# A change to a kernel

A Trainium2 kernel in raw Bass. Each change is traced through the code before it is run; then its result is given, and at the end why.

## The inputs

The reference program's inputs, by name, type and shape:

~~~text
L0_attn_x: float32 [2, 1024, 256]
L0_attn_W_qkv: float32 [8192, 256]
L0_attn_W_z: float32 [4096, 256]
L0_attn_W_b: float32 [32, 256]
L0_attn_W_a: float32 [32, 256]
L0_attn_W_out: float32 [256, 4096]
L0_attn_conv_w: float32 [8192, 4]
L0_attn_dt_bias: float32 [32]
L0_attn_A_log: float32 [32]
L0_attn_norm_w: float32 [128]
L0_ffn_gate_w: float32 [256, 64]
L0_ffn_bias: float32 [64]
L0_ffn_w_gate: float32 [64, 256, 96]
L0_ffn_w_up: float32 [64, 256, 96]
L0_ffn_w_down: float32 [64, 96, 256]
L0_ffn_ws_gate: float32 [256, 96]
L0_ffn_ws_up: float32 [256, 96]
L0_ffn_ws_down: float32 [96, 256]
~~~

## The kernel

This version passes the check below. Parts that the changes do not touch are left out, as marked.

~~~python
from contextlib import ExitStack
import concourse.bass as bass
from concourse import mybir
ALU = mybir.AluOpType
ACT = mybir.ActivationFunctionType
AX = mybir.AxisListType
F32 = mybir.dt.float32
F16 = mybir.dt.float16
U32 = mybir.dt.uint32
P = 128
B, S, H = 2, 1024, 256
KT = H // P
D = 128
NK = 16
NV = 2 * NK
C = 64
NC = S // C
# ... lines 18 to 25 left out
E = 64
TOP = 6
EG, KG = 8, 4
F = 96
CAP = 48
ROUTE_SCALE = 2.5
NTAB = 4
TOKENS = B * S
# ... lines 34 to 39 left out
def sems(ctx, nc, names):
    return {n: ctx.enter_context(nc.semaphore(n)) for n in names.split()}
def at_start(count):
    return isinstance(count, int) and count == 0
def in_register(eng, count):
    if not isinstance(count, int):
        eng.compute_val(count)
    return count
def u_half(u):
    return slice(u * C, (u + 1) * C)
class LayerNorm:
    def __init__(self, ctx, nc, name):
# ... lines 52 to 59 left out
        self.s = sems(ctx, nc, " ".join(f"{name}_{x}" for x in "averaged centred squared inverted done".split()))
# ... lines 61 to 63 left out
    def vector(self, eng, src, dst, before_group=None):
        v = self.nc.vector
        for g in range(GROUPS):
# ... lines 67 to 69 left out
            v.tensor_reduce(self.total[:, a], src[:, a], AX.X, ALU.add).then_inc(self.sem("averaged"), 1)
            eng.wait_ge(self.sem("averaged"), 2 * g + 1)
            v.tensor_scalar(self.mean[:, a], self.total[:, a], -1.0 / H, None, ALU.mult).then_inc(self.sem("averaged"), 1)
            eng.wait_ge(self.sem("averaged"), 2 * g + 2)
            v.tensor_tensor(dst[:, a], src[:, a], self.mean[:, a].unsqueeze(2).broadcast_to([P, GC, H]),
                            ALU.add).then_inc(self.sem("centred"), 1)
        for g in range(GROUPS):
            a = slice(g * GC, (g + 1) * GC)
            eng.wait_ge(self.sem("inverted"), 2 * g + 3)
            v.tensor_tensor(dst[:, a], dst[:, a], self.inv[:, a].unsqueeze(2).broadcast_to([P, GC, H]),
                            ALU.mult).then_inc(self.sem("done"), 1)
    def scalar(self, eng, dst):
        a = self.nc.scalar
        for g in range(GROUPS):
            eng.wait_ge(self.sem("centred"), g + 1)
            for c in range(g * GC, (g + 1) * GC):
                if c:
                    eng.wait_ge(self.sem("squared"), c)
                a.activation(self.squares[:], dst[:, c], ACT.Square, accum_out=self.sumsq[:, c:c + 1]).then_inc(self.sem("squared"), 1)
    def gpsimd(self, eng):
        p = self.nc.gpsimd
        p.memset(self.minus_half[:], -0.5).then_inc(self.sem("inverted"), 1)
        for g in range(GROUPS):
            a = slice(g * GC, (g + 1) * GC)
            eng.wait_ge(self.sem("squared"), (g + 1) * GC)
            p.tensor_scalar(self.var[:, a], self.sumsq[:, a], 1.0 / H, EPS_LN, ALU.mult, ALU.add).then_inc(self.sem("inverted"), 1)
            eng.wait_ge(self.sem("inverted"), 2 * g + 2)
            p.tensor_tensor(self.inv[:, a], self.var[:, a], self.minus_half[:], ALU.pow).then_inc(self.sem("inverted"), 1)
def setup(nc, io, k):
    with ExitStack() as ctx:
        def sb(name, shape, dt=F32):
            return ctx.enter_context(nc.sbuf_tensor(name, shape, dt))
        ps = [ctx.enter_context(nc.psum_tensor(f"setup_bank{i}", [P, 512], F32)) for i in range(6)]
# ... lines 103 to 114 left out
        s = sems(ctx, nc, """x_in weights_in tables_zeroed masks_cleared masks_ready turned x_copied ba_done summed row_turned
            pre_ready gate_exp gate_log gate_step gates_done hc_done sums_out rows_copied rows_exp rows_out cols_in col_exp col_step
            cols_done""")
        flat = lambda ap: ap.rearrange("p c h -> p (c h)")
        block = ctx.enter_context(nc.Block())
        @block.sync
        def _(sp):
            for b in range(B):
                sp.dma_start(k.x_tok[b * C:(b + 1) * C], io["x"][b].rearrange("(c i) h -> i c h", i=C)).then_inc(s["x_in"], 16)
            for dst, src in ((w_ba[:], io["w_ba"]), (dt_row[:], io["dt_bias"].partition_broadcast(P)),
                             (a_row[:], io["A_log"].partition_broadcast(P)), (k.half_norm_w[:], io["norm_w"])):
                sp.dma_start(dst, src).then_inc(s["weights_in"], 16)
# ... lines 127 to 132 left out
            for src, dst in ((g_hc, g_col), (beta_hc, beta_col), (last_hc, last_col)):
                for u in range(2):
                    for b in range(B):
                        sp.dma_start(dst[u_half(u), b], src[u_half(b), u].rearrange("p j c -> p (j c)")).then_inc(s["cols_in"], 16)
            sp.wait_ge(s["rows_exp"], 1)
            sp.wait_ge(s["rows_copied"], 4)
            for src, dst in ((gT, k.g_rows), (eT, k.e_rows)):
                for b in range(B):
                    sp.dma_start(dst[0:NK].rearrange("j u r b t -> (j u) r b t")[:, :, b],
                                 src[:, b].rearrange("h (r t) -> h r t", r=NB)).then_inc(s["rows_out"], 16)
                sp.dma_start(dst[NK].rearrange("u r b t -> u (r b t)"), zeros[:]).then_inc(s["rows_out"], 16)
            sp.wait_ge(s["rows_out"], 16 * 6)
            sp.wait_ge(s["tables_zeroed"], 16 * NTAB * ZPARTS)
        @block.gpsimd
        def _(pool):
# ... lines 148 to 161 left out
            g_.affine_select(out=k.ident[:], in_=k.ident[:], compare_op=ALU.not_equal, fill=1.0, base=0,
                             pattern=[[-1, P]], channel_multiplier=1)
            g_.affine_select(out=tri[:], in_=tri[:], compare_op=ALU.is_ge, fill=0.0, base=0,
                             pattern=[[1, P]], channel_multiplier=-1).then_inc(s["masks_cleared"], 1)
            steps = 2
            for u in range(2):
                h = u_half(u)
                for make in (lambda: g_.memset(halves[h, h], 1.0),
                             lambda: g_.affine_select(out=k.ident_half[h], in_=k.ident_half[h], compare_op=ALU.not_equal, fill=1.0,
                                                      base=0, pattern=[[-1, C]], channel_multiplier=1),
                             lambda: g_.affine_select(out=k.mask_l[h], in_=k.mask_l[h], compare_op=ALU.is_gt, fill=NEG, base=0,
                                                      pattern=[[-1, C]], channel_multiplier=1),
                             lambda: g_.affine_select(out=k.mask_u[h], in_=k.mask_u[h], compare_op=ALU.is_ge, fill=NEG, base=0,
                                                      pattern=[[1, C]], channel_multiplier=-1)):
# ... lines 176 to 183 left out
        def _(dve):
# ... lines 185 to 189 left out
            for i in range(2):
                a8 = slice(i * 8, (i + 1) * 8)
                v.tensor_tensor(pre[:, a8], ps[2 + i][:].rearrange("p (c h) -> p c h", c=8)[:, :, NV:],
                                dt_row[:].unsqueeze(1).broadcast_to([P, 8, NV]), ALU.add).then_inc(s["gate_step"], 1)
# ... lines 194 to 204 left out
            v.tensor_tensor(g[:], soft[:], neg_a[:].unsqueeze(1).broadcast_to([P, NC, NV]), ALU.mult).then_inc(s["gates_done"], 1)
            dve.wait_ge(s["summed"], 1)
            v.tensor_copy(flat(g_sum[:]), ps[4][:]).then_inc(s["sums_out"], 1)
            v.tensor_copy(flat(g_last[:]), ps[5][:]).then_inc(s["sums_out"], 1)
# ... lines 209 to 215 left out
            for i in range(4):
                v.tensor_copy(gT[:, :, i * 4 * C:(i + 1) * 4 * C].rearrange("h b (c i) -> h c b i", i=C),
                              ps[i][0:NV].rearrange("h (c b i) -> h c b i", c=4, b=B)).then_inc(s["rows_copied"], 1)
# ... lines 219 to 228 left out
        def _(act):
            a = nc.scalar
            ln.scalar(act, xn)
            for c in range(NC):
                act.wait_ge(s["turned"], c + 1)
                a.copy(k.xT[:, :, c], ps[c % 2][:, 0:KT * P].rearrange("p (k b i) -> p k b i", k=KT, b=B)).then_inc(s["x_copied"], 1)
# ... lines 235 to 239 left out
            a.activation(soft[:], g[:], ACT.Ln, bias=k.ones_col[:]).then_inc(s["gate_log"], 1)
            for i in range(2):
                a8 = slice(i * 8, (i + 1) * 8)
                last = a.activation(beta[:, a8], ps[2 + i][:].rearrange("p (c h) -> p c h", c=8)[:, :, 0:NV], ACT.Sigmoid)
            last.then_inc(s["gate_exp"], 1)
# ... lines 245 to 251 left out
        def _(pe):
            pe.wait_ge(s["masks_ready"], 1)
            for c in range(NC):
# ... lines 255 to 259 left out
                mm.then_inc(s["turned"], 1)
# ... lines 261 to 269 left out
            nc.tensor.matmul(ps[5][:], halves[:], flat(g[:]), start=True, stop=True).then_inc(s["summed"], 1)
# ... lines 271 to 275 left out
def delta_rule(nc, io, k, pairs):
    with ExitStack() as ctx:
        def sb(name, shape, dt=F32):
            return ctx.enter_context(nc.sbuf_tensor(name, shape, dt))
# ... lines 280 to 323 left out
        s = sems(ctx, nc, """w_in w_z_in conv_w_in w_out_in g_in e_in started
# ... lines 325 to 339 left out
        def _(sp):
            def load_projection(pair):
                src = io["w_proj"][bass.ds(pair, 1)].rearrange("o p k t c -> (o p) k t c")
                sp.dma_start(w_proj[:], src[:, :, 0:Z_]).then_inc(s["w_in"], 16)
                sp.dma_start(conv_w[:], io["conv_w"][bass.ds(pair, 1)].rearrange("o p t w -> (o p) t w")).then_inc(s["conv_w_in"], 16)
            def load_w_z(pair):
                src = io["w_proj"][bass.ds(pair, 1)].rearrange("o p k t c -> (o p) k t c")
                sp.dma_start(w_z[:], src[:, :, Z_:]).then_inc(s["w_z_in"], 16)
            def load_w_out(pair):
                sp.dma_start(w_out[:], io["w_out"][bass.ds(pair, 1)].rearrange("o p u h -> (o p) u h")).then_inc(s["w_out_in"], 16)
            def load_g(pair, rr):
                for u in range(2):
                    src = k.g_rows[bass.ds(pair, 1), u, bass.ds(rr, 1)].rearrange("o q b t -> (o q) (b t)")
                    sp.dma_start(g_blk[u_half(u)], src.broadcast_to([C, B * BLK])).then_inc(s["g_in"], 16)
            def load_e(pair, rr):
                for u in range(2):
                    src = k.e_rows[bass.ds(pair, 1), u, bass.ds(rr, 1)].rearrange("o q b t -> (o q) (b t)")
                    sp.dma_start(e_blk[:, u], src.broadcast_to([P, B * BLK])).then_inc(s["e_in"], 16)
# ... lines 358 to 367 left out
            def body(pair, rr, n):
                ahead = lambda by: (pair, rr + by) if rr_is_low(rr, by) else (pair + 1, rr + by - NB)
                if isinstance(rr, int) and rr == NB - 2:
                    sp.wait_ge(s["projected_v"], n + 2)
                    sp.wait_ge(s["conv_steps"], 12 * n + 24)
                    load_projection(pair + 1)
                if isinstance(rr, int) and rr == NB - 1:
                    sp.wait_ge(s["projected_z"], n + 1)
                    load_w_z(pair + 1)
                sp.wait_ge(s["qg_ready"], n + 2)
                load_e(*ahead(2))
                sp.wait_ge(s["diffed"], n + 3)
                load_g(*ahead(3))
                if isinstance(rr, int) and rr == NB - 1:
                    sp.wait_ge(s["y_projected"], 2 * n + 2)
                    load_w_out(pair + 1)
# ... lines 384 to 394 left out
        def _(pe):
            te = nc.tensor
# ... lines 397 to 421 left out
            def turn(m, q, p):
                pe.wait_ge(s["kqv_ready"], 2 * m + 2)
                for b in range(B):
                    te.transpose(bank[2][:, b * P:(b + 1) * P], kkq[:, q, b, p, 0:2].rearrange("p u i -> p (u i)"), k.ident[:])
                    mm = te.transpose(bank[2][:, (2 + b) * P:(3 + b) * P], vs[:, b, p].rearrange("p u i -> p (u i)"), k.ident[:])
                mm.then_inc(s["turned"], 1)
# ... lines 428 to 540 left out
            def body(pair, rr, n, odd, crossing, last):
# ... lines 542 to 590 left out
        def _(act):
# ... lines 592 to 620 left out
            def token_major(m, q, p):
                act.wait_ge(s["turned"], 2 * m + p + 1)
# ... lines 623 to 629 left out
            def take_u(m):
                act.wait_ge(s["u_turned"], m + 1)
                a.copy(UL[:, 0, :, 0], bank[4][:].rearrange("p (b x) -> p b x", b=2 * B)[:, :, 0:C]).then_inc(s["u_out"], 1)
# ... lines 633 to 642 left out
            def take_values(st):
                act.wait_ge(s["vt_done"], st + 1)
                a.copy(vt[:].rearrange("p b d -> p (b d)"), bank[7][:, 0:B * D]).then_inc(s["vt_out"], 1)
# ... lines 646 to 675 left out
            def body(pair, rr, n, odd, crossing, last):
                m, q, st = n + 1, 1 - odd, 2 * n
                token_major(m, q, 0)
                take_u(m)
                take_values(st)
                take_ul(m, 1)
                core_squares(st)
                if crossing and not last:
                    act.wait_ge(s["conv_w_in"], 16 * (pair + 2))
                take_raw(n + 2, 0)
                take_ul(m, 2)
                token_major(m, q, 1)
                core_scaled(st)
                take_ul(m, 3)
                tanh_conv(n + 2, 0)
                take_ul(m, 4)
                take_raw(n + 2, 1)
                take_values(st + 1)
                take_ul(m, 5)
                square_kq(n + 2, odd)
                core_squares(st + 1)
                core_scaled(st + 1)
                tanh_conv(n + 2, 1)
                tanh_z(n + 1)
                decays(n + 2)
            per_pair(act, body)
        @block.vector
        def _(dve):
# ... lines 704 to 711 left out
            def silu(m, i, q):
# ... lines 713 to 720 left out
                else:
                    if not at_start(m):
                        dve.wait_ge(s["turned"], 2 * m)
# ... lines 724 to 778 left out
            def add_y(st, chunk):
                dve.wait_ge(s["y_projected"], st + 1)
                y = k.y_sum[:, bass.ds(chunk, 1)].rearrange("p o h -> p (o h)")
                v.tensor_tensor(y, bank[2][:, 0:H], y, ALU.add).then_inc(s["y_added"], 1)
# ... lines 783 to 801 left out
            def body(pair, rr, n, odd, crossing, last):
                m, q, st, slot = n + 1, 1 - odd, 2 * n, 2 * odd
                make_r(st, slot)
                make_l(m, q)
                take_p(m, 2, q)
                convolve(n + 2, 0)
                convolve(n + 2, 1)
                update(st, False)
                take_p(m, 3, q)
                make_r(st + 1, slot + 1)
                silu(n + 2, 0, odd)
                take_p(m, 4, q)
                gate(st, odd, 0)
                convolve(n + 2, 2)
                take_p(m, 5, q)
                convolve(n + 2, 3)
                update(st + 1, last)
                add_y(st, 2 * rr)
                take_ssq(n + 2)
                gate(st + 1, odd, 1)
                take_p(m, 6, q)
                silu(n + 2, 1, odd)
                silu_z(n + 1, q)
                add_y(st + 1, 2 * rr + 1)
            per_pair(dve, body)
        @block.gpsimd
        def _(pool):
# ... lines 829 to 863 left out
            def scales(m, q):
# ... lines 865 to 878 left out
                scaled, loaded = in_register(pool, m + 1), in_register(pool, 32 * m + 32)
                ready()
                pool.wait_ge(s["q_steps"], scaled)
                pool.wait_ge(s["e_in"], loaded)
# ... lines 883 to 885 left out
            def decay_queries(m, q):
                pool.wait_ge(s["e_in"], 32 * m + 32)
                if not isinstance(m, int):
# ... lines 889 to 894 left out
            def first_product(m):
                pool.wait_ge(s["p_out"], 5 * m + 1)
                pool.wait_ge(s["u_out"], m + 1)
                mm = g.tensor_tensor(prod[:, 0], UL[:, 0, :, 0], k.ident_half[:].unsqueeze(1).broadcast_to([P, 2 * B, C]), ALU.add)
                mm.then_inc(s["p1_ready"], 1)
            def decay_state(st, n, slot):
# ... lines 901 to 903 left out
                g.tensor_tensor(f(state_d), f(state), s_dec[:, slot].rearrange("p b u -> p (b u)").unsqueeze(2).broadcast_to([P, 2 * B, D]),
                                ALU.mult).then_inc(s["s_decayed"], 1)
            def rms_factor(st, slot):
                pool.wait_ge(s["squares_out"], 2 * st + 2)
                g.tensor_tensor(core_ms[:], core_ss[:], q_scale2[:, slot], ALU.mult).then_inc(s["f_steps"], 1)
                first = in_register(pool, 3 * st + 1)
# ... lines 910 to 930 left out
            def body(pair, rr, n, odd, crossing, last):
                m, q, st, slot = n + 1, 1 - odd, 2 * n, 2 * odd
                decay_state(st, n, slot)
                decay_queries(m, q)
                history(n + 2, crossing and not last)
                first_product(m)
                gate_differences(n + 2)
                rms_factor(st, slot)
                decay_state(st + 1, n, slot + 1)
                rms_factor(st + 1, slot + 1)
                norms(n + 2)
                scales(n + 2, odd)
            per_pair(pool, body)
class Kept:
    def __init__(self, ctx, nc):
        def sb(name, shape):
            return ctx.enter_context(nc.sbuf_tensor(name, shape, F32))
        self.x_tok = sb("x_tok", [P, NC, H])
        self.y_sum = sb("y_sum", [P, NC, H])
        self.xT = sb("xT", [P, KT, NC, B, C])
        self.ident = sb("ident", [P, P])
        self.ident_half = sb("ident_half", [P, C])
        self.ones_col = sb("ones_col", [P, 1])
# ... lines 954 to 962 left out
        self.token_rows = nc.dram_tensor("token_rows", (TOKENS, H + E), F32, kind="Internal").ap()
        self.tables = [nc.dram_tensor(f"table{t}", (TOKENS + CAP, H), F32, kind="Internal").ap() for t in range(NTAB)]
        self.slots = ctx.enter_context(nc.sbuf_tensor("slots", [CAP, E, 2], U32))
        self.g_rows = nc.dram_tensor("g_rows", (NK + 1, 2, NB, B, BLK), F32, kind="Internal").ap()
        self.e_rows = nc.dram_tensor("e_rows", (NK + 1, 2, NB, B, BLK), F32, kind="Internal").ap()
def by_token(rows):
    return rows[0:TOKENS].rearrange("(b c i) h -> b i c h", b=B, i=C)
def route(nc, io, k):
    with ExitStack() as ctx:
        def sb(name, shape, dt=F32):
            return ctx.enter_context(nc.sbuf_tensor(name, shape, dt))
        ps = [ctx.enter_context(nc.psum_tensor(f"route_bank{i}", [P, 512], F32)) for i in range(8)]
        rows = sb("rows", [P, NC, H + E])
        hn, weights = rows[:, :, 0:H], rows[:, :, H:]
        gate_w = sb("gate_w", [P, KT, E])
        bias = sb("bias", [P, E])
        per_expert = [P, NC, E]
        scores, biased, a_, b_, c_, sel, pos = (sb(n, per_expert) for n in ("scores", "biased", "work_a", "work_b", "work_c", "sel", "pos"))
        sel16 = sb("sel16", per_expert, F16)
        per_group = [P, NC, EG]
        m1, m2, cnt, gscore, rank = (sb(n, per_group) for n in ("m1", "m2", "cnt", "gscore", "rank"))
        before = sb("before", [P, EG, EG])
        resets = sb("resets", per_expert)
        top8 = sb("top8", [P, NC, 8])
# ... lines 987 to 1003 stand in the diff
        block = ctx.enter_context(nc.Block())
        @block.sync
# ... lines 1006 to 1015 stand in the diff
            g = nc.gpsimd
            done = [0]
            def one(ins):
                ins.then_inc(s["consts"], 1)
                done[0] += 1
                pool.wait_ge(s["consts"], done[0])
            one(g.memset(tri16[:], 1.0))
            one(g.affine_select(out=tri16[:], in_=tri16[:], compare_op=ALU.is_gt, fill=0.0, base=0, pattern=[[1, P]],
                                channel_multiplier=-1))
# ... lines 1025 to 1027 left out
            one(g.memset(halves16[C:P, C:P], 1.0))
            one(g.memset(cross16[:], 0.0))
            one(g.memset(cross16[0:C, C:P], 1.0))
            one(g.memset(before[:], 1.0))
            one(g.affine_select(out=before[:], in_=before[:], compare_op=ALU.is_gt, fill=0.0, base=0, pattern=[[1, EG], [-1, EG]],
# ... lines 1033 to 1039 stand in the diff
            one(g.tensor_copy(token16[:], token_no[:]))
            one(g.iota(spare[:], pattern=[[0, 1]], base=TOKENS, channel_multiplier=1, allow_small_or_imprecise_dtypes=True))
            g.memset(earlier[:, 0:1], 0.0).then_inc(s["consts_ready"], 1)
            ln1.gpsimd(pool)
            ln2.gpsimd(pool)
        @block.scalar
        def _(act):
            a = nc.scalar
            ln1.scalar(act, hn)
            ln2.scalar(act, hn)
            for c in range(NC):
                act.wait_ge(s["turned"], c + 1)
                a.copy(k.xT[:, :, c], ps[c % 2][:, 0:KT * P].rearrange("p (k b i) -> p k b i", k=KT, b=B)).then_inc(s["copied"], 1)
            act.wait_ge(s["logits"], 1)
# ... lines 1054 to 1059 stand in the diff
            for c in range(NC):
                if c >= 2:
                    pe.wait_ge(s["copied"], c - 1)
                pe.wait_ge(ln2.sem("done"), c // GC + 1)
                for kt in range(KT):
# ... lines 1065 to 1076 stand in the diff
                r16 = rows_of(sel16[:])[:, i * 512:(i + 1) * 512]
                te.matmul(ps[4 + i][:], tri16[:], r16, start=True, stop=True)
                te.matmul(ps[6 + i][:], halves16[:], r16, start=True, stop=True)
            for c in range(NC):
                mm = te.matmul(ps[0][:, 0:E], cross16[:], sel16[:, c], start=(c == 0), stop=(c == NC - 1))
            mm.then_inc(s["counted"], 1)
# ... lines 1083 to 1096 stand in the diff
            done = [0]
            def one(ins):
# ... lines 1099 to 1111 stand in the diff
            gflat = lambda ap: ap.rearrange("p c g -> p (c g)")
            over = lambda ap: gflat(ap).unsqueeze(2).broadcast_to(wide)
            one(v.tensor_reduce(gflat(m1[:]), by_group(biased[:]), AX.X, ALU.max))
            one(v.tensor_tensor(by_group(a_[:]), by_group(biased[:]), over(m1[:]), ALU.is_equal))
            one(v.tensor_reduce(gflat(cnt[:]), by_group(a_[:]), AX.X, ALU.add))
            one(v.scalar_tensor_tensor(out=rows_of(b_[:]), in0=rows_of(a_[:]), scalar=NEG, in1=rows_of(biased[:]), op0=ALU.mult, op1=ALU.add))
            one(v.tensor_reduce(gflat(m2[:]), by_group(b_[:]), AX.X, ALU.max))
            one(v.tensor_scalar(cnt[:], cnt[:], 2.0, -2.0 * NEG, ALU.is_ge, ALU.mult))
            one(v.tensor_scalar(cnt[:], cnt[:], NEG, None, ALU.add))
# ... lines 1121 to 1126 stand in the diff
            one(v.tensor_tensor(as_pairs(a_[:]), other, own, ALU.is_gt))
            one(v.tensor_tensor(as_pairs(b_[:]), other, own, ALU.is_equal))
            one(v.tensor_tensor(b_[:], b_[:], before[:].rearrange("p g h -> p (g h)").unsqueeze(1).broadcast_to(per_expert), ALU.mult))
# ... lines 1130 to 1139 stand in the diff
            one(v.tensor_reduce(above[:], a_[:], AX.X, ALU.add))
            one(v.tensor_tensor_scan(rows_of(c_[:]), rows_of(resets[:]), rows_of(b_[:]), 0.0, ALU.mult, ALU.add))
            one(v.tensor_tensor(c_[:], c_[:], above[:].unsqueeze(2).broadcast_to(per_expert), ALU.add))
            one(v.scalar_tensor_tensor(out=rows_of(b_[:]), in0=rows_of(c_[:]), scalar=float(TOP), in1=rows_of(b_[:]), op0=ALU.is_le, op1=ALU.mult))
# ... lines 1144 to 1149 stand in the diff
            v.tensor_scalar(weights, c_[:], ROUTE_SCALE, None, ALU.mult).then_inc(s["rows_ready"], 1)
            dve.wait_ge(s["counted"], 1)
            one(v.tensor_copy(earlier[:, 0], ps[0][:, 0:E]))
            for c in range(NC):
                one(v.tensor_tensor(earlier[:, c + 1], ps[6 + c // 8][:, (c % 8) * E:(c % 8 + 1) * E], earlier[:, c], ALU.add))
            for i in range(2):
                a8 = slice(i * 8, (i + 1) * 8)
                mm = v.tensor_tensor(pos[:, a8], ps[4 + i][:].rearrange("p (c e) -> p c e", e=E), earlier[:, a8], ALU.add)
                one(mm)
            one(v.tensor_scalar(b_[:], sel[:], -2.0 * CAP, 2.0 * CAP, ALU.mult, ALU.add))
            v.tensor_tensor(place16[:], pos[:], b_[:], ALU.add).then_inc(s["ranks_ready"], 1)
            dve.wait_ge(s["ranks_ready"], 1)
# ... lines 1162 to 1174 stand in the diff
            one(v.scalar_tensor_tensor(out=k.slots[:, :, 1], in0=found[:], scalar=-1.0, in1=empty[:], op0=ALU.add, op1=ALU.add))
def experts(nc, io, k):
    with ExitStack() as ctx:
# ... lines 1178 to 1205 stand in the diff
                    sp.dma_start(w_in[:, h, t], io["w_gate_up"][bass.ds(q * NTAB + t, 1)].rearrange("o p g k f -> (o p) g k f")).then_inc(s[f"w_in_{h}"], 16)
# ... lines 1207 to 1291 stand in the diff
                        i = (g * NTAB + t) * CAP
                        for kt in range(KT):
# ... lines 1294 to 1317 stand in the diff
                act.wait_ge(s["upped"], q + 1)
                a.activation(act_g[:], ps[2 + h][0:F, 0:NTAB * CAP], ACT.Silu).then_inc(s["silued"], 1)
            per_four(act, body)
# ... lines 1321 to 1340 stand in the diff
            return ctx.enter_context(nc.sbuf_tensor(name, shape, dt))
        part = [sb(f"part{t}", [P, NC, H]) for t in range(NTAB)]
        ln = LayerNorm(ctx, nc, "ln_out")
        s = sems(ctx, nc, "paired sums out_ready stored " + " ".join(f"parts_in_{g}" for g in range(GROUPS)))
# ... lines 1345 to 1347 left out
        def _(sp):
            for g, a in enumerate(groups):
                for t in range(NTAB):
                    for b in range(B):
                        sp.dma_start(part[t][u_half(b), a], by_token(k.tables[t])[b][:, a]).then_inc(s[f"parts_in_{g}"], 16)
            for g, a in enumerate(groups):
# ... lines 1354 to 1358 left out
        def _(pool):
            for g, a in enumerate(groups):
                pool.wait_ge(s[f"parts_in_{g}"], 16 * B * NTAB)
# ... lines 1362 to 1367 left out
        def _(dve):
            v = nc.vector
            def add_parts(g):
                a = groups[g]
                dve.wait_ge(s[f"parts_in_{g}"], 16 * B * NTAB)
                v.tensor_tensor(part[1][:, a], part[1][:, a], part[0][:, a], ALU.add).then_inc(s["sums"], 1)
                dve.wait_ge(s["paired"], g + 1)
                v.tensor_tensor(k.y_sum[:, a], k.y_sum[:, a], part[2][:, a], ALU.add).then_inc(s["sums"], 1)
                dve.wait_ge(s["sums"], 3 * g + 2)
                v.tensor_tensor(k.y_sum[:, a], k.y_sum[:, a], part[1][:, a], ALU.add).then_inc(s["sums"], 1)
                dve.wait_ge(s["sums"], 3 * g + 3)
            ln.vector(dve, k.y_sum, part[0], add_parts)
            for g, a in enumerate(groups):
                dve.wait_ge(ln.sem("done"), g + 1)
                v.tensor_tensor(part[0][:, a], part[0][:, a], k.x_tok[:, a], ALU.add).then_inc(s["out_ready"], 1)
def build(nc, io, out):
    with ExitStack() as ctx:
        k = Kept(ctx, nc)
        setup(nc, io, k)
        delta_rule(nc, io, k, NK)
        route(nc, io, k)
        experts(nc, io, k)
        combine(nc, io, k, out)
def laid_out(v):
# ... lines 1392 to 1399 left out
    for pair in [*range(NK), NK - 1]:
        rows, first = tiles_of(pair)
        w_proj.append(np.stack([w[a:a + D] for w, a in zip(rows, first)]).reshape(NT, D, KT, P).transpose(3, 2, 0, 1))
        conv_w.append(np.stack([v["L0_attn_conv_w"][a:a + D] for a in first[:4]], axis=1))
        w_out.append(v["L0_attn_W_out"][:, 2 * pair * D:(2 * pair + 2) * D].reshape(H, 2, D).transpose(2, 1, 0))
    kfirst = lambda w: w.reshape(KT, P, w.shape[-1]).transpose(1, 0, 2)
    gate_up = np.stack([v["L0_ffn_w_gate"], v["L0_ffn_w_up"]], axis=1)
    return {
        "x": v["L0_attn_x"], "w_proj": np.stack(w_proj), "conv_w": np.stack(conv_w), "w_out": np.stack(w_out),
        "w_ba": np.concatenate([v["L0_attn_W_b"], v["L0_attn_W_a"]]).reshape(2 * NV, KT, P).transpose(2, 1, 0),
        "dt_bias": v["L0_attn_dt_bias"], "A_log": v["L0_attn_A_log"], "norm_w": v["L0_attn_norm_w"].reshape(D, 1),
        "gate_w": kfirst(v["L0_ffn_gate_w"]), "bias": v["L0_ffn_bias"],
        "w_gate_up": gate_up.reshape(E, 2, KT, P, F).transpose(0, 3, 1, 2, 4), "w_down": v["L0_ffn_w_down"],
        "ws_gate": kfirst(v["L0_ffn_ws_gate"]), "ws_up": kfirst(v["L0_ffn_ws_up"]), "ws_down": v["L0_ffn_ws_down"],
    }
def kernel(**inputs):
# ... lines 1416 to 1419 left out
    arrays, io = {}, {}
    for name, a in laid_out({n: np.asarray(a) for n, a in inputs.items()}).items():
        arrays[f"in_{name}"] = np.ascontiguousarray(a)
        io[name] = nc.dram_tensor(f"in_{name}", a.shape, mybir.dt.from_np(a.dtype), kind="ExternalInput").ap()
    out = nc.dram_tensor("out", (B, S, H), F32, kind="ExternalOutput").ap()
    build(nc, io, out)
    got = run_bass_kernel_spmd(nc, [arrays], core_ids=[0])
    return got.results[0]["out"]
~~~

## The check

Each version is built for the chip and then run in the instruction-level simulator with its race detector on. The run must end, and the outputs must be finite and agree with the reference within bounds. A version can fail by a data race, a semaphore race, a deadlock, NaN or inf, wrong values, a read of memory that it has not written, or a refusal by the build. The simulator fills memory that was never written with NaN and refuses most reads of bytes that still belong to an earlier tile.

## Change 1, to the kernel above

~~~diff
--- before.py
+++ after.py
@@ -987,17 +987,21 @@
         above, wsum, winv = sb("above", [P, NC]), sb("wsum", [P, NC]), sb("winv", [P, NC])
         earlier = sb("earlier", [P, NC + 1, E])
         tri16, halves16, cross16 = (sb(n, [P, P], F16) for n in ("tri16", "halves16", "cross16"))
-        slot_no = sb("slot_no", [P, CAP], F16)
+        slot_no = sb("slot_no", [P, CAP, E], F16)
         place16 = sb("place16", per_expert, F16)
-        onehot = sb("onehot", [P, 2, E, CAP], F16)
+        onehot = sb("onehot", [P, 2, CAP, E], F16)
         token_no = sb("token_no", [P, NC])
         token16 = sb("token16", [P, NC], F16)
-        found_row = sb("found_row", [1, E * CAP])
+        found_row = sb("found_row", [1, CAP * E])
         found = sb("found", [CAP, E])
         empty, spare = sb("empty", [CAP, E]), sb("spare", [CAP, 1])
+        wsg, wsu, wsd = sb("wsg", [P, KT, F]), sb("wsu", [P, KT, F]), sb("wsd", [F, H])
+        sh_g = sb("sh_g", [F, 512])
+        sh_h = sb("sh_h", [F, 2, 512])
+        NSH = 4
         ln1, ln2 = LayerNorm(ctx, nc, "ln_attn"), LayerNorm(ctx, nc, "ln_mid")
         s = sems(ctx, nc, """loaded added consts consts_ready turned copied logits scored step top_done sel_ready counted
-            ranks_ready onehot_ready matched row_out spread rows_ready rows_out """)
+            ranks_ready onehot_ready matched row_out spread rows_ready rows_out sh_up sh_silu sh_hidden sh_down sh_out """)
         rows_of = lambda ap: ap.rearrange("p c e -> p (c e)")
         by_group = lambda ap: ap.rearrange("p c (g e) -> p (c g) e", g=EG)
         wide = [P, NC * EG, E // EG]
@@ -1006,10 +1010,14 @@
         def _(sp):
             sp.dma_start(gate_w[:], io["gate_w"]).then_inc(s["loaded"], 16)
             sp.dma_start(bias[:], io["bias"].partition_broadcast(P)).then_inc(s["loaded"], 16)
+            for dst, src in ((wsg, "ws_gate"), (wsu, "ws_up"), (wsd, "ws_down")):
+                sp.dma_start(dst[:], io[src]).then_inc(s["loaded"], 16)
             sp.wait_ge(s["rows_ready"], 1)
             sp.wait_ge(ln2.sem("done"), GROUPS)
             for b in range(B):
                 sp.dma_start(by_token(k.token_rows)[b], rows[u_half(b)]).then_inc(s["rows_out"], 16)
+            sp.wait_ge(s["row_out"], 6)
+            sp.dma_start(found[:], found_row[:].rearrange("o (s e) -> o s e", e=E)).then_inc(s["spread"], 16)
             sp.wait_ge(s["rows_out"], 32)
         @block.gpsimd
         def _(pool):
@@ -1033,7 +1041,7 @@
                                 channel_multiplier=0))
             one(g.memset(resets[:], 1.0))
             one(g.memset(resets[:, :, 0:1], 0.0))
-            one(g.iota(slot_no[:], pattern=[[1, CAP]], base=0, channel_multiplier=0, allow_small_or_imprecise_dtypes=True))
+            one(g.iota(slot_no[:], pattern=[[1, CAP], [0, E]], base=0, channel_multiplier=0, allow_small_or_imprecise_dtypes=True))
             for b in range(B):
                 one(g.iota(token_no[u_half(b)], pattern=[[C, NC]], base=1 + b * S, channel_multiplier=1,
                            allow_small_or_imprecise_dtypes=True))
@@ -1054,6 +1062,15 @@
             for i in range(2):
                 mm = a.activation(scores[:, i * 8:(i + 1) * 8], ps[2 + i][:].rearrange("p (c e) -> p c e", e=E), ACT.Sigmoid)
             mm.then_inc(s["scored"], 1)
+            for q in range(NSH):
+                act.wait_ge(s["sh_up"], q + 1)
+                if q >= 1:
+                    act.wait_ge(s["sh_hidden"], q)
+                a.activation(sh_g[:], ps[4 + 2 * (q % 2)][0:F, :], ACT.Silu).then_inc(s["sh_silu"], 1)
+                for c in range(4):
+                    n = 4 * q + c
+                    act.wait_ge(s["sh_down"], n + 1)
+                    a.copy(k.y_sum[:, n], ps[n % 2][:, 0:H]).then_inc(s["sh_out"], 1)
         @block.tensor
         def _(pe):
             te = nc.tensor
@@ -1065,12 +1082,27 @@
                     mm = te.transpose(ps[c % 2][:, kt * P:(kt + 1) * P], hn[:, c, kt * P:(kt + 1) * P], k.ident[:])
                 mm.then_inc(s["turned"], 1)
             pe.wait_ge(s["copied"], NC)
-            pe.wait_ge(s["loaded"], 32)
+            pe.wait_ge(s["loaded"], 16 * 5)
             for c in range(NC):
                 for kt in range(KT):
                     mm = te.matmul(ps[2 + c // 8][:, (c % 8) * E:(c % 8 + 1) * E], k.xT[:, kt, c].rearrange("p b i -> p (b i)"),
                                    gate_w[:, kt], start=(kt == 0), stop=(kt == KT - 1))
             mm.then_inc(s["logits"], 1)
+            for q in range(NSH):
+                if q >= 2:
+                    pe.wait_ge(s["sh_hidden"], q - 1)
+                for g, w in enumerate((wsg, wsu)):
+                    for kt in range(KT):
+                        mm = te.matmul(ps[4 + 2 * (q % 2) + g][0:F, :], w[:, kt], k.xT[:, kt, 4 * q:4 * q + 4].rearrange("p c b i -> p (c b i)"),
+                                       start=(kt == 0), stop=(kt == KT - 1))
+                mm.then_inc(s["sh_up"], 1)
+                pe.wait_ge(s["sh_hidden"], q + 1)
+                for c in range(4):
+                    n = 4 * q + c
+                    if n >= 2:
+                        pe.wait_ge(s["sh_out"], n - 1)
+                    te.matmul(ps[n % 2][:, 0:H], sh_h[:, q % 2, c * P:(c + 1) * P], wsd[:], start=True, stop=True).then_inc(s["sh_down"], 1)
+            pe.wait_ge(s["sh_out"], NC)
             pe.wait_ge(s["sel_ready"], 1)
             pe.wait_ge(s["consts_ready"], 1)
             for i in range(2):
@@ -1083,14 +1115,10 @@
             pe.wait_ge(s["ranks_ready"], 1)
             for c in range(NC):
                 pe.wait_ge(s["onehot_ready"], c + 1)
-                flat = onehot[:, c % 2].rearrange("p e s -> p (e s)")
+                flat = onehot[:, c % 2].rearrange("p s e -> p (s e)")
                 for q in range(6):
                     mm = te.matmul(ps[q][0:1, :], token16[:, c:c + 1], flat[:, q * 512:(q + 1) * 512], start=(c == 0), stop=(c == NC - 1))
                 mm.then_inc(s["matched"], 1)
-            pe.wait_ge(s["row_out"], 6)
-            for e in range(E):
-                mm = te.matmul(ps[6][0:CAP, e:e + 1], found_row[:, e * CAP:(e + 1) * CAP], k.ones_col[0:1], start=True, stop=True)
-            mm.then_inc(s["spread"], 1)
         @block.vector
         def _(dve):
             v = nc.vector
@@ -1099,13 +1127,18 @@
                 ins.then_inc(s["step"], 1)
                 done[0] += 1
                 dve.wait_ge(s["step"], done[0])
+            def shared_hidden(q):
+                dve.wait_ge(s["sh_silu"], q + 1)
+                if q >= 2:
+                    dve.wait_ge(s["sh_down"], 4 * (q - 1))
+                v.tensor_tensor(sh_h[:, q % 2], ps[4 + 2 * (q % 2) + 1][0:F, :], sh_g[:], ALU.mult).then_inc(s["sh_hidden"], 1)
             ln1.vector(dve, k.y_sum, hn)
             for g in range(GROUPS):
                 a = slice(g * GC, (g + 1) * GC)
                 dve.wait_ge(ln1.sem("done"), g + 1)
                 v.tensor_tensor(k.x_tok[:, a], k.x_tok[:, a], hn[:, a], ALU.add).then_inc(s["added"], 1)
             ln2.vector(dve, k.x_tok, hn, lambda g: dve.wait_ge(s["added"], g + 1))
-            dve.wait_ge(s["loaded"], 32)
+            dve.wait_ge(s["loaded"], 16 * 5)
             dve.wait_ge(s["scored"], 1)
             dve.wait_ge(s["consts_ready"], 1)
             one(v.tensor_tensor(biased[:], scores[:], bias[:].unsqueeze(1).broadcast_to(per_expert), ALU.add))
@@ -1121,6 +1154,7 @@
             one(v.tensor_tensor(cnt[:], cnt[:], m1[:], ALU.min))
             one(v.tensor_tensor(m2[:], m2[:], cnt[:], ALU.max))
             one(v.tensor_tensor(gscore[:], m1[:], m2[:], ALU.add))
+            shared_hidden(0)
             pairs = [P, NC, EG, EG]
             as_pairs = lambda ap: ap.rearrange("p c (g h) -> p c g h", g=EG)
             other, own = gscore[:].unsqueeze(2).broadcast_to(pairs), gscore[:].unsqueeze(3).broadcast_to(pairs)
@@ -1130,10 +1164,12 @@
             one(v.tensor_tensor(a_[:], a_[:], b_[:], ALU.add))
             one(v.tensor_reduce(gflat(rank[:]), a_[:].rearrange("p c (g h) -> p (c g) h", g=EG), AX.X, ALU.add))
             one(v.tensor_scalar(rank[:], rank[:], float(KG), NEG, ALU.is_ge, ALU.mult))
+            shared_hidden(1)
             one(v.tensor_tensor(by_group(c_[:]), by_group(biased[:]), over(rank[:]), ALU.add))
             for c in range(NC):
                 v.max(out=top8[:, c], in_=c_[:, c]).then_inc(s["top_done"], 1)
             dve.wait_ge(s["top_done"], NC)
+            shared_hidden(2)
             least = top8[:, :, TOP - 1:TOP].broadcast_to(per_expert)
             one(v.tensor_tensor(a_[:], c_[:], least, ALU.is_gt))
             one(v.tensor_tensor(b_[:], c_[:], least, ALU.is_equal))
@@ -1144,6 +1180,7 @@
             one(v.tensor_tensor(sel[:], a_[:], b_[:], ALU.add))
             v.tensor_copy(sel16[:], sel[:]).then_inc(s["sel_ready"], 1)
             one(v.tensor_tensor(c_[:], scores[:], sel[:], ALU.mult))
+            shared_hidden(3)
             one(v.tensor_reduce(wsum[:], c_[:], AX.X, ALU.add))
             one(v.reciprocal(winv[:], wsum[:]))
             one(v.tensor_tensor(c_[:], c_[:], winv[:].unsqueeze(2).broadcast_to(per_expert), ALU.mult))
@@ -1162,13 +1199,11 @@
             for c in range(NC):
                 if c >= 2:
                     dve.wait_ge(s["matched"], c - 1)
-                v.tensor_tensor(onehot[:, c % 2], place16[:, c].unsqueeze(2).broadcast_to([P, E, CAP]),
-                                slot_no[:].unsqueeze(1).broadcast_to([P, E, CAP]), ALU.is_equal).then_inc(s["onehot_ready"], 1)
+                v.tensor_tensor(onehot[:, c % 2], place16[:, c].unsqueeze(1).broadcast_to([P, CAP, E]), slot_no[:], ALU.is_equal).then_inc(s["onehot_ready"], 1)
             dve.wait_ge(s["matched"], NC)
             for q in range(6):
                 v.tensor_copy(found_row[:, q * 512:(q + 1) * 512], ps[q][0:1, :]).then_inc(s["row_out"], 1)
-            dve.wait_ge(s["spread"], 1)
-            one(v.tensor_copy(found[:], ps[6][0:CAP, 0:E]))
+            dve.wait_ge(s["spread"], 16)
             one(v.tensor_scalar(k.slots[:, :, 0], found[:], -1.0, 0.0, ALU.add, ALU.max))
             one(v.tensor_scalar(spare[:], spare[:], 1.0, None, ALU.add))
             one(v.tensor_scalar(empty[:], found[:], 0.0, spare[:], ALU.is_equal, ALU.mult))
@@ -1178,28 +1213,22 @@
         def sb(name, shape, dt=F32):
             return ctx.enter_context(nc.sbuf_tensor(name, shape, dt))
         ps = [ctx.enter_context(nc.psum_tensor(f"moe_bank{i}", [P, 512], F32)) for i in range(8)]
-        wsg, wsu, wsd = sb("wsg", [P, KT, F]), sb("wsu", [P, KT, F]), sb("wsd", [F, H])
         w_in = sb("w_gate_up", [P, 2, NTAB, 2, KT, F])
         w_down = sb("w_down", [F, 2, NTAB, H])
-        at = sb("slot_rows", [CAP, 2, NTAB, 2], U32)
-        xg = sb("gathered", [CAP, 2, NTAB, H + E])
+        at = sb("slot_rows", [CAP, 4, NTAB, 2], U32)
+        xg = sb("gathered", [CAP, 4, NTAB, H + E])
         xgT = sb("gatheredT", [P, 2, NTAB, KT, CAP])
         act_g = sb("act_g", [F, NTAB * CAP])
         hidden = sb("hidden", [F, 2, NTAB * CAP])
-        scaled = sb("scaled", [CAP, 2, NTAB, H])
+        scaled = sb("scaled", [CAP, 4, NTAB, H])
         credit = sb("credit", [1, 1])
-        sh_g = sb("sh_g", [F, 2, 512])
-        sh_h = sb("sh_h", [F, 2, 512])
-        s = sems(ctx, nc, "sh_in pool_started sh_up sh_silu sh_hidden sh_down sh_out located " +
-                 "turned turn_out upped silued multiplied downed weighted w_in_0 w_in_1 gathered_0 gathered_1 " +
+        s = sems(ctx, nc, "pool_started located " +
+                 "turned turn_out upped silued multiplied downed weighted w_in_0 w_in_1 gathered_0 gathered_1 gathered_2 gathered_3 " +
                  " ".join(f"added_{t}" for t in range(NTAB)))
-        NSH = 4
-        ROUNDS = E // (2 * NTAB)
+        FOURS = E // NTAB
         block = ctx.enter_context(nc.Block())
         @block.sync
         def _(sp):
-            for dst, src in ((wsg, "ws_gate"), (wsu, "ws_up"), (wsd, "ws_down")):
-                sp.dma_start(dst[:], io[src]).then_inc(s["sh_in"], 16)
             def load(q, h):
                 four = bass.ds(q * NTAB, NTAB)
                 for t in range(NTAB):
@@ -1207,85 +1236,73 @@
                 sp.dma_start(w_down[:, h], io["w_down"][four].rearrange("e f h -> f e h")).then_inc(s[f"w_in_{h}"], 16)
             for h in range(2):
                 load(h, h)
-            with sp.Fori(0, ROUNDS - 1) as r:
+            with sp.Fori(0, FOURS // 2 - 1) as r:
                 for h in range(2):
                     sp.wait_ge(s["downed"], 2 * r + h + 1)
                     load(2 * r + 2 + h, h)
             for h in range(2):
-                sp.wait_ge(s[f"w_in_{h}"], 16 * (NTAB + 1) * ROUNDS)
+                sp.wait_ge(s[f"w_in_{h}"], 16 * (NTAB + 1) * (FOURS // 2))
         @block.gpsimd
         def _(pool):
             g = nc.gpsimd
-            def gather(q, r, h):
-                e0 = q * NTAB
-                if not isinstance(q, int):
-                    scaled_ = in_register(pool, q - 1)
-                    landed = in_register(pool, 16 * (q - 1))
+            def gather(q, w):
+                if not (isinstance(q, int) and q < 4):
+                    used = in_register(pool, q - 3)
                     pool.wait_ge(s["pool_started"], 1)
-                    pool.wait_ge(s["weighted"], scaled_)
-                    for t in range(NTAB):
-                        pool.wait_ge(s[f"added_{t}"], landed)
-                g.tensor_copy(at[:, h], k.slots[:, bass.ds(e0, NTAB)]).then_inc(s["located"], 1)
+                    pool.wait_ge(s["weighted"], used)
+                g.tensor_copy(at[:, w], k.slots[:, bass.ds(q * NTAB, NTAB)]).then_inc(s["located"], 1)
                 made = in_register(pool, q + 1)
                 pool.wait_ge(s["pool_started"], 1)
                 pool.wait_ge(s["located"], made)
                 for t in range(NTAB):
-                    g.indirect_dma_start(xg[:, h, t], None, k.token_rows, bass.IndirectOffsetOnAxis(ap=at[:, h, t, 0:1], axis=0),
-                                         bounds_check=TOKENS - 1, oob_is_err=True).then_inc(s[f"gathered_{h}"], 16)
-            def add(q, h):
+                    g.indirect_dma_start(xg[:, w, t], None, k.token_rows, bass.IndirectOffsetOnAxis(ap=at[:, w, t, 0:1], axis=0),
+                                         bounds_check=TOKENS - 1, oob_is_err=True).then_inc(s[f"gathered_{w}"], 16)
+            def add(q, w):
                 done = in_register(pool, q + 1)
-                pool.wait_ge(s["pool_started"], 1)
+                if not (isinstance(q, int) and q == 0):
+                    landed = in_register(pool, 16 * q)
+                    pool.wait_ge(s["pool_started"], 1)
+                    for t in range(NTAB):
+                        pool.wait_ge(s[f"added_{t}"], landed)
+                else:
+                    pool.wait_ge(s["pool_started"], 1)
                 pool.wait_ge(s["weighted"], done)
-                if isinstance(q, int) and q == 2 * ROUNDS - 1:
-                    for t in range(NTAB):
-                        pool.wait_ge(s[f"added_{t}"], 16 * q)
                 for t in range(NTAB):
-                    g.indirect_dma_start(k.tables[t], bass.IndirectOffsetOnAxis(ap=at[:, h, t, 1:2], axis=0), scaled[:, h, t], None,
+                    g.indirect_dma_start(k.tables[t], bass.IndirectOffsetOnAxis(ap=at[:, w, t, 1:2], axis=0), scaled[:, w, t], None,
                                          bounds_check=TOKENS + CAP - 1, oob_is_err=True, compute_op=ALU.add).then_inc(s[f"added_{t}"], 16)
             g.memset(credit[:], 0.0).then_inc(s["pool_started"], 1)
-            for h in range(2):
-                gather(h, 0, h)
-            with pool.Fori(0, ROUNDS - 1) as r:
-                for h in range(2):
-                    add(2 * r + h, h)
-                    gather(2 * r + 2 + h, r + 1, h)
-            for h in range(2):
-                add(2 * ROUNDS - 2 + h, h)
+            for q in range(3):
+                gather(q, q)
+            gather(3, 3)
+            add(0, 0)
+            with pool.Fori(1, FOURS // 4) as r:
+                for w in range(4):
+                    gather(4 * r + w, w)
+                    add(4 * r + w - 3, (w + 1) % 4)
+            for q in range(FOURS - 3, FOURS):
+                add(q, q % 4)
             for t in range(NTAB):
-                pool.wait_ge(s[f"added_{t}"], 16 * 2 * ROUNDS)
+                pool.wait_ge(s[f"added_{t}"], 16 * FOURS)
         def per_four(eng, body):
-            with eng.Fori(0, ROUNDS) as r:
+            with eng.Fori(0, FOURS // 2) as r:
                 for h in range(2):
                     body(2 * r + h, r, h)
         @block.tensor
         def _(pe):
             te = nc.tensor
-            pe.wait_ge(s["sh_in"], 48)
-            for q in range(NSH):
-                if q >= 2:
-                    pe.wait_ge(s["sh_hidden"], q - 1)
-                for g, w in enumerate((wsg, wsu)):
-                    for kt in range(KT):
-                        mm = te.matmul(ps[2 * (q % 2) + g][0:F, :], w[:, kt], k.xT[:, kt, 4 * q:4 * q + 4].rearrange("p c b i -> p (c b i)"),
-                                       start=(kt == 0), stop=(kt == KT - 1))
-                mm.then_inc(s["sh_up"], 1)
-                pe.wait_ge(s["sh_hidden"], q + 1)
-                for c in range(4):
-                    n = 4 * q + c
-                    if n >= 2:
-                        pe.wait_ge(s["sh_out"], n - 1)
-                    te.matmul(ps[4 + n % 2][:, 0:H], sh_h[:, q % 2, c * P:(c + 1) * P], wsd[:], start=True, stop=True).then_inc(s["sh_down"], 1)
-            pe.wait_ge(s["sh_out"], NC)
-            def body(q, r, h):
+            def turn(r, w):
+                h = w % 2
                 landed = in_register(pe, 16 * NTAB * (r + 1))
-                pe.wait_ge(s["sh_in"], 48)
-                pe.wait_ge(s[f"gathered_{h}"], landed)
+                pe.wait_ge(s["pool_started"], 1)
+                pe.wait_ge(s[f"gathered_{w}"], landed)
                 for t in range(NTAB):
                     for kt in range(KT):
                         i = (t * KT + kt) * CAP
-                        mm = te.transpose(ps[h][:, i:i + CAP], xg[:, h, t, kt * P:(kt + 1) * P], k.ident[0:CAP, 0:CAP])
+                        mm = te.transpose(ps[h][:, i:i + CAP], xg[:, w, t, kt * P:(kt + 1) * P], k.ident[0:CAP, 0:CAP])
                 mm.then_inc(s["turned"], 1)
-                pe.wait_ge(s[f"w_in_{h}"], 16 * (NTAB + 1) * (r + 1))
+            def body(q, r, w, last=False):
+                h, r2 = w % 2, 2 * r + w // 2
+                pe.wait_ge(s[f"w_in_{h}"], 16 * (NTAB + 1) * (r2 + 1))
                 pe.wait_ge(s["turn_out"], q + 1)
                 for g in range(2):
                     for t in range(NTAB):
@@ -1294,24 +1311,22 @@
                             mm = te.matmul(ps[2 + h][0:F, i:i + CAP], w_in[:, h, t, g, kt], xgT[:, h, t, kt],
                                            start=(kt == 0), stop=(kt == KT - 1))
                 mm.then_inc(s["upped"], 1)
+                if not last:
+                    turn(r + w // 3, (w + 1) % 4)
                 pe.wait_ge(s["multiplied"], q + 1)
                 for t in range(NTAB):
                     mm = te.matmul(ps[4 + 2 * h + t // 2][0:CAP, (t % 2) * H:(t % 2 + 1) * H], hidden[:, h, t * CAP:(t + 1) * CAP],
                                    w_down[:, h, t], start=True, stop=True)
                 mm.then_inc(s["downed"], 1)
-            per_four(pe, body)
+            turn(0, 0)
+            with pe.Fori(0, FOURS // 4 - 1) as r:
+                for w in range(4):
+                    body(4 * r + w, r, w)
+            for w in range(4):
+                body(FOURS - 4 + w, FOURS // 4 - 1, w, w == 3)
         @block.scalar
         def _(act):
             a = nc.scalar
-            for q in range(NSH):
-                act.wait_ge(s["sh_up"], q + 1)
-                if q >= 2:
-                    act.wait_ge(s["sh_hidden"], q - 1)
-                a.activation(sh_g[:, q % 2], ps[2 * (q % 2)][0:F, :], ACT.Silu).then_inc(s["sh_silu"], 1)
-                for c in range(4):
-                    n = 4 * q + c
-                    act.wait_ge(s["sh_down"], n + 1)
-                    a.copy(k.y_sum[:, n], ps[4 + n % 2][:, 0:H]).then_inc(s["sh_out"], 1)
             def body(q, r, h):
                 act.wait_ge(s["turned"], q + 1)
                 a.copy(xgT[:, h].rearrange("p t k s -> p (t k s)"), ps[h][:, 0:NTAB * KT * CAP]).then_inc(s["turn_out"], 1)
@@ -1321,20 +1336,18 @@
         @block.vector
         def _(dve):
             v = nc.vector
-            for q in range(NSH):
-                dve.wait_ge(s["sh_silu"], q + 1)
-                if q >= 2:
-                    dve.wait_ge(s["sh_down"], 4 * (q - 1))
-                v.tensor_tensor(sh_h[:, q % 2], ps[2 * (q % 2) + 1][0:F, :], sh_g[:, q % 2], ALU.mult).then_inc(s["sh_hidden"], 1)
-            def body(q, r, h):
+            def body(q, w):
+                h = w % 2
                 dve.wait_ge(s["silued"], q + 1)
                 v.tensor_tensor(hidden[:, h], ps[2 + h][0:F, NTAB * CAP:2 * NTAB * CAP], act_g[:], ALU.mult).then_inc(s["multiplied"], 1)
                 dve.wait_ge(s["downed"], q + 1)
                 for t in range(NTAB):
-                    mm = v.tensor_scalar(scaled[:, h, t], ps[4 + 2 * h + t // 2][0:CAP, (t % 2) * H:(t % 2 + 1) * H],
-                                         xg[:, h, t, bass.ds(H + q * NTAB + t, 1)], None, ALU.mult)
+                    mm = v.tensor_scalar(scaled[:, w, t], ps[4 + 2 * h + t // 2][0:CAP, (t % 2) * H:(t % 2 + 1) * H],
+                                         xg[:, w, t, bass.ds(H + q * NTAB + t, 1)], None, ALU.mult)
                 mm.then_inc(s["weighted"], 1)
-            per_four(dve, body)
+            with dve.Fori(0, FOURS // 4) as r:
+                for w in range(4):
+                    body(4 * r + w, w)
 def combine(nc, io, k, out):
     with ExitStack() as ctx:
         def sb(name, shape, dt=F32):
~~~

### Trace

**Step 1. Hunks in order.**
- Route buffers: `slot_no` becomes [P, CAP, E], `onehot` [P, 2, CAP, E], `found_row` slot-major. `wsg`, `wsu`, `wsd`, `sh_g` (single) and `sh_h`, with the `sh_*` semaphores, come in.
- Route sync: three weight loads on `loaded`; a DMA `found <- found_row` on `spread`.
- Route gpsimd: iota pattern `[[1, CAP], [0, E]]`.
- Route scalar, tensor, vector: shared expert on banks 4 to 7 and 0, 1; `loaded` waits become 80; the spread matmuls and the copy from `ps[6]` go.
- Experts buffers: `at`, `xg`, `scaled` go from 2 to 4 slots.
- Experts gpsimd: `gather` loses its `added_t` waits; `add` gains them; loop `Fori(1, FOURS // 4)`, FOURS = 16.
- Experts tensor: `turn` of the next four moves inside `body`. Scalar and vector lose the shared expert.

**Step 2. Space and layout in route.** Growth per partition is 6048 for `slot_no`, 768 + 768 + 1024 for the weights, 2048 and 4096 for `sh_g`, `sh_h`: about 14.4 KiB. The printed buffers of route and `Kept` sum to well below 208 KiB. Column s * 64 + e of the onehot row lands in `found_row`, and `"o (s e) -> o s e"` sends slot s to partition s of `found`. Six chunks of 512 make 3072 = 48 * 64. The layout agrees.

**Step 3. The found DMA.** Source [1, 48, 64] keeps its partition in dim 0; destination is [48, 64]; both hold 3072 fp32. Whether the builder minds the extra unit dimension is not shown. SP waits `row_out` 6, DVE waits `spread` 16 before reading `found`, which is the full count of one DMA. SP reaches it after `rows_ready` and `ln2 done`, both raised before the onehot loop. Nothing circular.

**Step 4. Shared expert semaphores.** q = 0: PE writes banks 4, 5 and raises `sh_up` 1; ACT reads 4, `sh_silu` 1; DVE reads 5, `sh_hidden` 1; PE writes bank 0, then 1, waiting `sh_out` n - 1 from n = 2. q = 1 uses 6, 7, and ACT's wait `sh_hidden` 1 protects the single `sh_g`. q = 2 reuses 4, 5 after `sh_hidden` 2 was already met. DVE's `sh_h[0]` rewrite waits `sh_down` 4. q = 3 is the same with 6, 7 and `sh_down` 8. PE then waits `sh_out` 16 before the rank matmuls reuse 4 to 7 and 0.
Could `sel_ready` lock it? DVE's `shared_hidden(3)` needs `sh_silu` 4, which needs `sh_up` 4, and PE raises that before its `sel_ready` wait. There is no cycle.

**Step 5. `k.y_sum` overwritten in route.** `ln1.vector` reads it. ACT's first write follows its own waits on ln1 `centred` for every group, and the reduces were waited through `averaged`. The old values are dead. Banks 0, 1 were released by `copied` 16; banks 2, 3 hold logits only. `loaded` totals 5 * 16 = 80 at both readers.

**Step 6. Experts, PE.** `turn(0, 0)`, then body(0): `upped` 1, turn(1), wait `multiplied` 1, down. In body(3), turn(r + 1, 0) waits `gathered_0` 128, which is gather(4). gather(4) needs `weighted` 1 and follows add(0), which also needs `weighted` 1: met. Last: body(15) has `last`, so no turn(16). `w_in_h` waits use r2 = 2r + w // 2: q = 15 wants 80 * 8, which SP supplies. No deadlock.
Banks: turn(q + 1) overwrites the bank of q - 1 after `turn_out` q + 1. `ps[2 + h]` is free after `multiplied`. The down banks of q - 2 were formerly covered by the gather's `weighted` wait; now PE waits `multiplied` q + 1, and DVE's strict FIFO puts that multiply after the `scaled` writes of q - 2. `act_g` is held because `upped` of q + 1 comes after PE's wait on `multiplied` of q.

**Step 7. Accumulates.** add(q) waits 16 * q on every `added_t`, so adds to one table never overlap. First trip in the loop: add(1, 1) with 16. Last: add(15, 3) with 240. The final wait is 256.

**Step 8. `xg` and `scaled` slots.** gather(4) rewrites `xg[:, 0]` after `weighted` 1; the transposes precede that. For `scaled[:, 0]` at q = 4: `downed` 5 requires turn(5), hence gather(5), issued after add(1), which waited for 16, so add(0) has landed. A middle trip q = 9 works likewise: gather(10) follows add(6), which waited 96.
At q = 15 no turn(16) exists. DVE writes `scaled[:, 3]` after `downed` 16, which leads back only to gather(15). The Pool order is add(11), gather(15), add(12); the wait that proves add(11) landed is inside add(12), after gather(15). No wait on `added_t` orders add(11)'s source read before that write. The Trainium skill's DMA page says a later descriptor's completion on the same queue proves earlier ones finished reading, which may cover this read. So this one depends on queue order together with gather(15)'s count, which `turn(15)` waits for.

**Step 9. The `at` slots.** The old gather waited `16 * (q - 1)` on each `added_t`, so the scatter two back had landed before `g.tensor_copy(at[:, h], ...)`. That wait went with the hunk. Pool now runs add(0, 0), four scatters with offsets `at[:, 0, t, 1:2]`, then gather(4, 0): the waits are `pool_started` 1 and `weighted` 1, both already met by add(0), and then `tensor_copy(at[:, 0], ...)`. Does anything make add(0) finish first? `added_t` >= 16 is asked only in add(1, 1), after the copy. The middle trip is alike: add(5) from slot 1, then gather(9) writes slot 1. The last is add(11) from slot 3, then gather(15) into slot 3.
Could Pool program order close it? The GPSIMD page of the Trainium skill says consecutive Pool instructions are not a barrier between the Q7 cores, and descriptors are built by a pair of cores. The core owning partitions 32 to 47 may write its share of `at` while the pair still reads offsets there. When exactly the offsets are read is not stated, but no wait separates the read from the write.

**Step 10. Weighing.** The route part and the counts hold. The overwrite of `at[:, q % 4]` directly behind the scatter of q - 4 comes first, at q = 4, and recurs twelve times. The `scaled[:, 3]` rewrite at q = 15 is a second, weaker case. The forecast is a data race reported on `at`. The remaining doubt is whether the offsets count as consumed when the scatter issues, in which case the version could pass.

Verdict before the run: it fails with a data race (chance of passing: 36 in 100).

### Result

The version failed with a data race.

~~~text
RaceCondition: Single-core race (core 0)
WRITE(slot_rows) without proper synchronization with prior op READ(slot_rows) that updates added_0 to 16, but this WRITE only waited on added_0 >= 0.
Prior Instruction I-5106 :  PL DMACopy out=[dt.float32@table0_set:[[256, 2096], [1, 256]]] in=[dt.float32@scaled_set:[[4096, 48], [1, 256]], dt.uint32@slot_rows_set+1:[[32, 48], [1, 1]], R[Pool_val_2095_5104]] queue=qPoolDynamic mode=Copy oob_is_err=True cce_op=AluOpType.add single_packet=False ant_dge_precooked=False  update:S[added_0]+=16
Current Instruction I-5127 :  PL TensorCopy out=[dt.uint32@slot_rows_set:[[32, 48], [1, 8]]] in=[dt.uint32@slots_set:R[Pool_tmp_5134][[128, 48], [1, 8]]]  update:S[located]++1
~~~

## Trying a fix

Step 9 found this: `slot_rows` is `at`, the prior read I-5106 is a scatter of `add` on `table0`, raising `added_0` to 16, and I-5127 is the next `gather`'s copy, still at `added_0` 0. The wait must precede the copy; calling `add` first supplies it.

~~~diff
--- before.py
+++ after.py
@@ -1278,6 +1278,6 @@
             with pool.Fori(1, FOURS // 4) as r:
                 for w in range(4):
+                    add(4 * r + w - 3, (w + 1) % 4)
                     gather(4 * r + w, w)
-                    add(4 * r + w - 3, (w + 1) % 4)
             for q in range(FOURS - 3, FOURS):
                 add(q, q % 4)
~~~

`add` of q - 3 waits for 16 * (q - 3) on every `added_t`, so the scatter of q - 4 lands before `gather` of q writes its slot. This also closes step 8's case: add(12) precedes gather(15). The gather now follows `weighted` q - 2, which needs only gathers up to q - 2, so no cycle forms. Counts and space stay. A second fault, hidden so far in the later experts code or in the values, is the main risk. Chance of passing: 88 in 100.

The patched version passed the check.

The pass confirms the reordering: every `gather(q)` in the loop now follows the `added_t` wait in `add(q - 3)`; the patched version was not run on a chip. It cures the fault and keeps the four slots and the early `turn`. It gives up some lead: the gather now follows `weighted` q - 2 instead of q - 3. Alternatively, `gather` could itself wait for 16 * (q - 3) before its copy.

## Why change 1 failed

The rule, from the message: Pool issue order alone does not close the scatter's read of its offsets; here the read still counted as open at the copy, because its completion increment had not been waited for. Before the change, `gather` itself had `pool.wait_ge(s[f"added_{t}"], landed)` with `16 * (q - 1)`, ahead of the copy.

Whether a chip is harmed is not settled: the GPSIMD page of the Trainium skill says consecutive Pool instructions are no barrier between Q7 cores, so an offset read after the copy is possible, but when the offsets are read is not established here.

The trace in hindsight. The forecast was right. Step 9 decided it and names the reported pair. One slip, in step 10: the overwrite "comes first, at q = 4, and recurs twelve times"; q = 4 to 15 is twelve cases in all, so eleven follow the first. The result settles the doubt in step 10: the checker does not take the offsets as consumed at issue. The second case, `scaled[:, 3]` at q = 15 in step 8, is in no message, so no run shows whether it would have been reported; the patched version lacks it, since `add(12)` waits for 192 before `gather(15)`, which proves `add(11)` landed. The queue order that step 8 leans on holds within each ring. Step 3 left the unit dimension of the found DMA open; the pass shows that the builder and simulator accept it.

To carry over. When a completion wait moves from one helper to another in a rotating-slot loop, check for each slot rewrite that the wait proving the old indirect DMA landed still precedes it, for the offset tile as well as for the data.
